# A change to a kernel

A Trainium2 kernel in Tile for eight cores. Each change is traced through the code before it is run; then its result is given, and at the end why.

## The reference

~~~python
import numpy as np
import jax
import jax.numpy as jnp
def _softmax(x, axis=-1):
    return jax.nn.softmax(x, axis=axis)
def _gelu(x):
    return jax.nn.gelu(x, approximate=True)
def _silu(x):
    return jax.nn.silu(x)
def _sigmoid(x):
    return jax.nn.sigmoid(x)
def _layernorm(x, axis=-1, eps=1e-05):
    m = jnp.mean(x, axis=axis, keepdims=True)
    v = jnp.var(x, axis=axis, keepdims=True)
    return (x - m) / jnp.sqrt(v + eps)
def _scatter_add(tgt, idx, src, axis=0):
    return tgt.at[idx].add(src)
def _segment_sum(src, seg, n):
    return jax.ops.segment_sum(src, seg, n)
kernel_name = 'mk_prb_d1_jaxref_r4_b4c94a'
def setup_float32(seed: int=0):
    np.random.seed(seed)
    _w = jnp.asarray
    def _L0_attn_setup():
        import jax, jax.numpy as jnp
        import numpy as np
        EMB = 256
        HEADS = 16
        HEAD_DIM = EMB // HEADS
        MAX_LEN = 250
        key = jax.random.key(0)
        ks = jax.random.split(key, 11)
        s = 0.02
        x = jax.random.normal(ks[0], (4, 256, EMB), dtype=jnp.float32)
        Wq = jax.random.normal(ks[1], (EMB, EMB), dtype=jnp.float32) * s
        bq = jnp.zeros((EMB,), dtype=jnp.float32)
        Wk = jax.random.normal(ks[2], (EMB, EMB), dtype=jnp.float32) * s
        bk = jnp.zeros((EMB,), dtype=jnp.float32)
        Wv = jax.random.normal(ks[3], (EMB, EMB), dtype=jnp.float32) * s
        bv = jnp.zeros((EMB,), dtype=jnp.float32)
        Wp = jax.random.normal(ks[4], (EMB, EMB), dtype=jnp.float32) * s
        bp = jnp.zeros((EMB,), dtype=jnp.float32)
        bias_table = jax.random.normal(ks[5], (2 * MAX_LEN - 1, HEADS), dtype=jnp.float32) * 0.02
        temperature = jnp.ones((1,), dtype=jnp.float32)
        return {'x': x, 'Wq': Wq, 'bq': bq, 'Wk': Wk, 'bk': bk, 'Wv': Wv, 'bv': bv, 'Wp': Wp, 'bp': bp, 'bias_table': bias_table, 'temperature': temperature}
    _L0_attn_in = _L0_attn_setup()
    def _L0_ffn_setup():
        import jax, jax.numpy as jnp
        import numpy as np
        def _binarize(w):
            alpha = jax.lax.stop_gradient(jnp.mean(jnp.abs(w), axis=1, keepdims=True))
            bw = alpha * jnp.sign(w)
            return w + jax.lax.stop_gradient(bw - w)
        key = jax.random.key(0)
        k1, k2, k3, k4, k5 = jax.random.split(key, 5)
        D, H = (256, 1024)
        x = jax.random.normal(k1, (64, 196, D), dtype=jnp.float32)
        w1 = jax.random.normal(k2, (H, D), dtype=jnp.float32) * 0.02
        b1 = jax.random.normal(k3, (H,), dtype=jnp.float32) * 0.02
        w2 = jax.random.normal(k4, (D, H), dtype=jnp.float32) * 0.02
        b2 = jax.random.normal(k5, (D,), dtype=jnp.float32) * 0.02
        return {'x': x, 'w1': w1, 'b1': b1, 'w2': w2, 'b2': b2}
    _L0_ffn_in = _L0_ffn_setup()
    _d = {'L0_attn_x': _L0_attn_in['x'], 'L0_attn_Wq': _L0_attn_in['Wq'], 'L0_attn_bq': _L0_attn_in['bq'], 'L0_attn_Wk': _L0_attn_in['Wk'], 'L0_attn_bk': _L0_attn_in['bk'], 'L0_attn_Wv': _L0_attn_in['Wv'], 'L0_attn_bv': _L0_attn_in['bv'], 'L0_attn_Wp': _L0_attn_in['Wp'], 'L0_attn_bp': _L0_attn_in['bp'], 'L0_attn_bias_table': _L0_attn_in['bias_table'], 'L0_attn_temperature': _L0_attn_in['temperature'], 'L0_ffn_w1': _L0_ffn_in['w1'], 'L0_ffn_b1': _L0_ffn_in['b1'], 'L0_ffn_w2': _L0_ffn_in['w2'], 'L0_ffn_b2': _L0_ffn_in['b2']}
    _x0 = _d['L0_attn_x']
    _d['L0_attn_x'] = jax.random.normal(jax.random.fold_in(jax.random.key(0), 1), (4, 2048, 256), dtype=_x0.dtype)
    del _x0
    return _d
def reference_float32(L0_attn_x, L0_attn_Wq, L0_attn_bq, L0_attn_Wk, L0_attn_bk, L0_attn_Wv, L0_attn_bv, L0_attn_Wp, L0_attn_bp, L0_attn_bias_table, L0_attn_temperature, L0_ffn_w1, L0_ffn_b1, L0_ffn_w2, L0_ffn_b2):
    def _L0_attn_ref(x, Wq, bq, Wk, bk, Wv, bv, Wp, bp, bias_table, temperature):
        import jax, jax.numpy as jnp
        import numpy as np
        EMB = 256
        HEADS = 16
        HEAD_DIM = EMB // HEADS
        MAX_LEN = 250
        B, N, C = x.shape
        H, D = (HEADS, C // HEADS)
        def split_heads(t):
            return t.reshape(B, N, H, D).transpose(0, 2, 1, 3)
        q = split_heads(x @ Wq + bq)
        k = split_heads(x @ Wk + bk)
        v = split_heads(x @ Wv + bv)
        energy = jnp.einsum('bhqd,bhkd->bhqk', q, k)
        pos = jnp.arange(N)
        rel = pos[:, None] - pos[None, :] + (N - 1)
        rel = jnp.clip(rel, 0, bias_table.shape[0] - 1)
        bias = bias_table[rel].transpose(2, 0, 1)
        energy = energy + bias[None]
        scaling = jnp.sqrt(jnp.float32(C))
        temp = jnp.clip(temperature[0], 0.1, 10.0)
        att = jax.nn.softmax(energy / (scaling * temp), axis=-1)
        out = jnp.einsum('bhqk,bhkd->bhqd', att, v)
        out = out.transpose(0, 2, 1, 3).reshape(B, N, C)
        return out @ Wp + bp
    def _L0_ffn_ref(x, w1, b1, w2, b2):
        import jax, jax.numpy as jnp
        import numpy as np
        def _binarize(w):
            alpha = jax.lax.stop_gradient(jnp.mean(jnp.abs(w), axis=1, keepdims=True))
            bw = alpha * jnp.sign(w)
            return w + jax.lax.stop_gradient(bw - w)
        bw1 = _binarize(w1)
        h = jnp.einsum('bsd,hd->bsh', x, bw1) + b1
        h = jax.nn.gelu(h, approximate=False)
        bw2 = _binarize(w2)
        out = jnp.einsum('bsh,dh->bsd', h, bw2) + b2
        return out
    x = L0_attn_x
    xn = _layernorm(x, axis=-1)
    x = x + _L0_attn_ref(xn, L0_attn_Wq, L0_attn_bq, L0_attn_Wk, L0_attn_bk, L0_attn_Wv, L0_attn_bv, L0_attn_Wp, L0_attn_bp, L0_attn_bias_table, L0_attn_temperature) + _L0_ffn_ref(xn, L0_ffn_w1, L0_ffn_b1, L0_ffn_w2, L0_ffn_b2)
    return x
_drawn_inputs = setup_float32
def setup_float32(seed=0):
    import zlib
    import numpy as np
    out = dict(_drawn_inputs(seed))
    spreads = {'L0_attn_bq': (0.0, 0.8),
     'L0_attn_bk': (0.0, 0.8),
     'L0_attn_bv': (0.0, 0.1),
     'L0_attn_bp': (0.0, 0.1)}
    factors = {'L0_attn_Wq': 8.0,
     'L0_attn_Wk': 8.0,
     'L0_attn_Wv': 8.0,
     'L0_attn_bias_table': 8.0,
     'L0_ffn_b1': 8.0,
     'L0_ffn_b2': 2.933}
    for name, (base, spread) in spreads.items():
        noise = np.random.default_rng([zlib.crc32(name.encode()), seed]).standard_normal(out[name].shape)
        drawn = base * np.exp(spread * noise) if base else spread * noise
        out[name] = jnp.asarray(drawn.astype(out[name].dtype))
    for name, factor in factors.items():
        out[name] = (out[name] * factor).astype(out[name].dtype)
    return out
def setup_inputs():
    return {k: jnp.asarray(v).astype(jnp.bfloat16) for k, v in setup_float32(0).items()}
def reference(**inputs):
    out = reference_float32(**{k: v.astype(jnp.float32) for k, v in inputs.items()})
    return jax.tree.map(lambda v: v.astype(jnp.bfloat16), out)
~~~

## The kernel

This version passes the check below. Lines that stand in the diff are not repeated here, as marked.

~~~python
# ... lines 1 to 4 stand in the diff
from contextlib import ExitStack
FP = mybir.dt.float32
BF = mybir.dt.bfloat16
ALU = mybir.AluOpType
ACTF = mybir.ActivationFunctionType
AX = mybir.AxisListType
ET = mybir.EngineType
NTOK = 2048
EMB = 256
NH = 16
NHG = 4
NT = 16
WLEN = 768
SLOTS = 3
# ... lines 19 to 25 stand in the diff
    nc = tc.nc
# ... lines 27 to 33 stand in the diff
    scr2 = nc.dram_tensor("bias_scr2", [NH, 512], BF)
# ... lines 35 to 41 stand in the diff
        ps_a = st.enter_context(tc.psum_pool(name="ps_a", bufs=1))
        ps_m = st.enter_context(tc.psum_pool(name="ps_m", bufs=1))
        st.enter_context(tc.manual_schedule(engines={ET.Activation, ET.PE, ET.DVE, ET.Pool}))
        nc.scalar.preload_act_table_set("natural_log_exp_and_others")
        xo = con.tile([128, NT, EMB], BF, name="xo")
        xv = ins["L0_attn_x"][0].rearrange("(i two p) c -> two p i c", two=2, p=128)
        own = xv[bass.ds(half, 1)].rearrange("o p i c -> (o p) i c")
        oth = xv[bass.ds(1 - half, 1)].rearrange("o p i c -> (o p) i c")
        nc.sync.dma_start(out=xo[:, 0:2], in_=own[:, 0:2])
        nc.sync.dma_start(out=xo[:, 2:4], in_=own[:, 2:4])
        wraw = {}
        def load_w(nm, eng):
            t = con.tile([128, 2, EMB], BF, name="raw" + nm)
            eng.dma_start(out=t[:], in_=ins["L0_attn_" + nm].rearrange("(k p) c -> p k c", p=128))
# ... lines 56 to 83 stand in the diff
            nc.gpsimd.memset(t[:], 0.0)
            wpad[nm] = t
        epsb = con.tile([128, 1], FP, name="epsb")
        nc.vector.memset(epsb[:], 1e-5)
        one1 = con.tile([1, 1], BF, name="one1")
# ... lines 89 to 98 stand in the diff
        bpb = con.tile([128, EMB], BF, name="bpb")
        b2b = con.tile([128, EMB], BF, name="b2b")
        b1b = con.tile([128, 8], BF, name="b1b")
        sc = con.tile([128, 1], FP, name="sc")
        bqk = con.tile([128, 3, NHG], FP, name="bqk")
# ... lines 104 to 109 stand in the diff
            for j in range(4):
                nc.sync.dma_start(out=wp_pad[32 * j:32 * j + 16, :, :], in_=wpv[j])
            nc.sync.dma_start(out=bpb[:], in_=ins["L0_attn_bp"][:].partition_broadcast(128))
            nc.sync.dma_start(out=b2b[:], in_=ins["L0_ffn_b2"][:].partition_broadcast(128))
            with nc.allow_non_contiguous_dma(reason="tiny"):
                nc.sync.dma_start(out=b1b[:], in_=ins["L0_ffn_b1"].rearrange("(t p) -> p t", p=128))
        mv = con.tile([128, NT, 2], FP, name="mv")
        rstd = con.tile([128, NT], FP, name="rstd")
        xnT = con.tile([128, 2, NTOK], BF, name="xnT")
# ... lines 119 to 142 stand in the diff
                nc.vector.tensor_copy(xnT[:, 0, cs], pt[:, 0, :])
# ... lines 144 to 160 stand in the diff
                for k in range(2):
                    nc.tensor.matmul(p[:, z, :], xnT[:, k, 128 * (i + z):128 * (i + z) + 128], wraw["Wv"][:, k, :], start=(k == 0), stop=(k == 1))
            nc.vector.tensor_copy(vt[:, i:i + 2, :, 0:16], p[:].rearrange("p z (h d) -> p z h d", d=16))
        biasT = con.tile([128, 4, NH, 128], BF, name="biasT")
        wext = con.tile([NH, WLEN], FP, name="wext")
# ... lines 166 to 172 stand in the diff
            nc.vector.tensor_copy(t498[:], pb[:, 498:499])
            nc.vector.tensor_scalar(whl[:, 0:499], pb[:, 0:499], t498[:], sc[0:NH, :], op0=ALU.subtract, op1=ALU.mult)
            nc.sync.dma_start(out=scr[:, :], in_=whl[:])
            nc.sync.dma_start(out=scr2[:, :], in_=whl[:, bass.ds(half * 256, 512)])
            sa, sb = scr[:, :], scr2[:, :]
            for blk in range(4):
                if blk < 2:
                    src = bass.AP(sa.tensor, 128 * (1 + 2 * blk), [[1, 128], [WLEN, NH], [1, 128]])
                else:
                    src = bass.AP(sb.tensor, 256 * (blk - 2), [[1, 128], [512, NH], [1, 128]])
                nc.sync.dma_start(out=biasT[:, blk], in_=src)
        alpha1 = con.tile([128, 8], FP, name="alpha1")
        b1 = con.tile([128, 8], FP, name="b1")
        w1T = con.tile([128, 2, 1024], BF, name="w1T")
        w2T = con.tile([128, 8, EMB], BF, name="w2T")
        al2 = con.tile([128, EMB], FP, name="al2")
        hT = con.tile([128, 8, 1024], BF, name="hT")
        base = con.tile([128, 8, EMB], FP, name="base")
        cb = con.tile([128, EMB], FP, name="cb")
        sg = w1p.tile([128, 8, EMB], BF, name="sg")
        sl = w1p.tile([128, 8, EMB], BF, name="sl")
# ... lines 194 to 229 stand in the diff
            for g in range(NHG):
                nc.tensor.matmul(pc[:], bvr[:, g, :], wp_pad[:, g, :], start=(g == 0), stop=(g == NHG - 1))
            nc.vector.tensor_add(cb[:], pc[:], bpb[:])
            nc.vector.tensor_add(cb[:], cb[:], b2b[:])
            for i in range(8):
                nc.gpsimd.tensor_tensor(base[:, i, :], xo[:, i, :], cb[:], op=ALU.add)
        def f_up(t):
            p = ps_s.tile([128, 2, 512], FP, name="S")
            for c in range(2):
# ... lines 239 to 251 stand in the diff
        units = []
        for bi, (q0, qw) in enumerate(QB):
            m = 512 // qw
            for g in range(NHG):
# ... lines 256 to 274 stand in the diff
            mine = ob[:, i0:i0 + n, :].rearrange("p i c -> p (i c)")
            every = dr.tile([128, 8, n * EMB], BF, name="every%d" % bi)
            with tc.collective(replica_groups=[list(range(8))], shared_outs=[every[:]], sems=1) as cc:
                (recv,) = cc.sems
                inc = cc.remote_dma_broadcast_einops(every[:], mine, remote_sem=recv, repeat="R p f -> S p R f")
# ... lines 280 to 301 stand in the diff
                for s, (bi, g, kg, j) in enumerate(tu):
                    q0, qw = QB[bi]
                    m = 512 // qw
                    if z >= m:
                        continue
                    r = slice(32 * j, 32 * j + 32)
                    kt = KORD[kg * m + z]
                    nc.tensor.matmul(S[:, s, z * qw:(z + 1) * qw], kT[r, g, 128 * kt:128 * kt + 128], qT[r, g, q0:q0 + qw], start=True, stop=True, tile_position=(32 * j, 0))
            for s, (bi, g, kg, j) in enumerate(tu):
                q0, qw = QB[bi]
                m = 512 // qw
                for z in range(m):
                    kt = KORD[kg * m + z]
                    for il in range(2):
                        if (kt, il) in BIAS and q0 <= 128 * il < q0 + qw:
                            a = z * qw + 128 * il - q0
                            nc.tensor.matmul(S[:, s, a:a + 128], flip[:], biasT[:, BIAS[(kt, il)], 4 * g + j, :], start=False, stop=True, skip_group_check=True)
            return S
        def emit_exp(tu, S):
            P = pp.tile([128, SLOTS, 512], BF, name="P")
# ... lines 322 to 352 stand in the diff
        pbias = ps_m.tile([128, 3, NHG], FP, name="M")
# ... lines 354 to 417 stand in the diff
~~~

## The check

Each version is built for the chip and then run in the instruction-level simulator with its race detector on. The run must end, and the outputs must be finite and agree with the reference within bounds. A version can fail by a data race, a semaphore race, a deadlock, NaN or inf, wrong values, a read of memory that it has not written, or a refusal by the build. The simulator fills memory that was never written with NaN and refuses most reads of bytes that still belong to an earlier tile. Tile gives a tile its slot at its first write; tiles of one tag take their slots in the order in which the code first writes them, while other ready work may be reordered; a deadlock over slots is found when the kernel is built. The race detector takes semaphore waits and drains, with what follows from them, as order. Queue order serves between TensorE's matmuls and transposes, except in the row-tile case below; on another engine it does not order a compute instruction's write after an earlier compute instruction's read, whatever the distance. It also counts as data races, when nothing orders them, two engines on one PSUM bank and 32-partition quadrant, reads included; two matmuls from different row tiles of one tiling mode into one bank and quadrant; and two Pool instructions in which different Q7 cores both read or both write the same 16 partitions, the cores being counted from each operand's start partition. A wait on an engine's compute instruction covers its earlier compute instructions. Most reads of SBUF or PSUM bytes last written under another tensor's name are refused, padding included.

## Change 1, to the kernel above

~~~diff
--- before.py
+++ after.py
@@ -1,4 +1,5 @@
 import numpy as np
+import ml_dtypes
 import concourse.bass as bass
 import concourse.tile as tile
 from concourse import mybir
@@ -19,7 +20,6 @@
 QB = [(0, 512), (512, 256), (768, 128), (896, 128)]
 KORD = [0, 1, 2, 3, 4, 5, 8, 9, 10, 11, 12, 13, 6, 7, 14, 15]
 BIAS = {(6, 0): 1, (7, 0): 0, (7, 1): 1, (14, 0): 3, (15, 0): 2, (15, 1): 3}
-GELU_AT = 41
 def input_shard_spec():
     return {"L0_attn_x": (("core_a", "core_b"), None, None)}
 def kernel(tc, ins, outs):
@@ -27,7 +27,7 @@
     out = outs[0]
     pid = nc.partition_id()
     half = pid % 2
-    ident_np = np.eye(128, dtype=np.float32)
+    ident_np = np.eye(128, dtype=np.float32).astype(ml_dtypes.bfloat16)
     ident_d = nc.inline_tensor(ident_np, name="ident_c")
     flip_d = nc.inline_tensor(np.ascontiguousarray(ident_np[::-1]), name="flip_c")
     scr = nc.dram_tensor("bias_scr", [NH, WLEN], BF)
@@ -35,7 +35,7 @@
     with ExitStack() as st:
         con = st.enter_context(tc.sbuf_pool(name="con", bufs=1))
         wk = st.enter_context(tc.sbuf_pool(name="wk", bufs=2))
-        pp = st.enter_context(tc.sbuf_pool(name="pp", bufs=4))
+        pp = st.enter_context(tc.sbuf_pool(name="pp", bufs=5))
         w1p = st.enter_context(tc.sbuf_pool(name="w1p", bufs=1))
         dr = st.enter_context(tc.tile_pool(name="dr", bufs=1, space=bass.MemoryType.DRAM))
         ps_s = st.enter_context(tc.psum_pool(name="ps_s", bufs=2))
@@ -56,28 +56,23 @@
             wraw[nm] = t
         load_w("Wk", nc.scalar)
         load_w("Wq", nc.scalar)
-        identf = con.tile([128, 128], FP, name="identf")
-        nc.scalar.dma_start(out=identf[:], in_=ident_d[:, :])
+        ident = con.tile([128, 128], BF, name="ident")
+        nc.scalar.dma_start(out=ident[:], in_=ident_d[:, :])
         brow = con.tile([1, 3, NH, 32], BF, name="brow")
         nc.gpsimd.memset(brow[:], 0.0)
         nc.gpsimd.memset(brow[:, 1, :, 16:17], 1.0)
         tmp1 = con.tile([128, 1], BF, name="tmp1")
         with nc.allow_non_contiguous_dma(reason="padded bias rows"):
-            for k, nm in enumerate(("bq", "bk")):
+            nc.scalar.dma_start(out=tmp1[:], in_=ins["L0_attn_temperature"][:].partition_broadcast(128))
+            for k, nm in enumerate(("bq", "bk", "bv")):
                 nc.sync.dma_start(out=brow[:, k, :, 0:16], in_=ins["L0_attn_" + nm].rearrange("(o h d) -> o h d", o=1, d=16))
-            nc.sync.dma_start(out=tmp1[:], in_=ins["L0_attn_temperature"][:].partition_broadcast(128))
             nc.sync.dma_start(out=xo[:, 4:8], in_=own[:, 4:8])
             load_w("Wv", nc.sync)
-            nc.sync.dma_start(out=brow[:, 2, :, 0:16], in_=ins["L0_attn_bv"].rearrange("(o h d) -> o h d", o=1, d=16))
         nc.sync.dma_start(out=xo[:, 8:12], in_=oth[:, 0:4])
         tab = con.tile([128, 4, NH], BF, name="tab")
-        nc.gpsimd.memset(tab[:], 0.0)
         tv = ins["L0_attn_bias_table"]
-        nc.sync.dma_start(out=tab[:, 0:3, :], in_=tv[0:384, :].rearrange("(k p) h -> p k h", p=128))
-        nc.sync.dma_start(out=tab[0:115, 3, :], in_=tv[384:499, :])
         nc.sync.dma_start(out=xo[:, 12:16], in_=oth[:, 4:8])
-        flipf = con.tile([128, 128], FP, name="flipf")
-        nc.sync.dma_start(out=flipf[:], in_=flip_d[:, :])
+        flip = con.tile([128, 128], BF, name="flip")
         wpad = {}
         for nm in ("Wk", "Wq"):
             t = con.tile([128, 2, NH, 32], BF, name="pad" + nm)
@@ -89,10 +84,10 @@
         nc.vector.memset(one1[:], 1.0)
         ones = con.tile([128, 128], BF, name="ones")
         nc.vector.memset(ones[:], 1.0 / 1024.0)
+        wz = con.tile([128, 512], BF, name="wz")
+        nc.vector.memset(wz[:], 0.0)
         vt = con.tile([128, NT, NH, 32], BF, name="vt")
         nc.gpsimd.memset(vt[:, 0:4, :, 16:32], 1.0)
-        flip = con.tile([128, 128], BF, name="flip")
-        ident = con.tile([128, 128], BF, name="ident")
         wp_pad = con.tile([128, NHG, EMB], BF, name="wp_pad")
         w1n = con.tile([128, 8, EMB], BF, name="w1n")
         w2n = con.tile([128, 2, 1024], BF, name="w2n")
@@ -104,6 +99,9 @@
         bqs = con.tile([128, NHG], FP, name="bqs")
         bv_b = con.tile([128, NHG], BF, name="bv_b")
         def later_loads():
+            nc.sync.dma_start(out=tab[:, 0:3, :], in_=tv[0:384, :].rearrange("(k p) h -> p k h", p=128))
+            nc.sync.dma_start(out=tab[0:115, 3, :], in_=tv[384:499, :])
+            nc.sync.dma_start(out=flip[:], in_=flip_d[:, :])
             nc.sync.dma_start(out=w1n[:], in_=ins["L0_ffn_w1"].rearrange("(t p) c -> p t c", p=128))
             nc.sync.dma_start(out=w2n[:], in_=ins["L0_ffn_w2"].rearrange("(t p) c -> p t c", p=128))
             wpv = ins["L0_attn_Wp"].rearrange("(g j d) c -> j d g c", j=4, d=16)
@@ -119,24 +117,27 @@
         kT = con.tile([128, NHG, NTOK], BF, name="kT")
         qT = con.tile([128, NHG, 1024], BF, name="qT")
         xns = {}
-        def st_tile(i):
-            bs = wk.tile([128, 6], FP, name="bs")
-            nc.vector.bn_stats(bs[:], xo[:, i, :])
-            nc.vector.bn_aggr(mv[:, i, :], bs[:])
-        def ln_rstd(c):
-            s = slice(4 * c, 4 * c + 4)
+        def stats(i0, n):
+            bs = [wk.tile([128, 6], FP, name="bs%d" % k) for k in range(n)]
+            for k in range(n):
+                nc.vector.bn_stats(bs[k][:], xo[:, i0 + k, :])
+                if k:
+                    nc.vector.bn_aggr(mv[:, i0 + k - 1, :], bs[k - 1][:])
+            nc.vector.bn_aggr(mv[:, i0 + n - 1, :], bs[n - 1][:])
+        def ln_rstd(i0, n):
+            s = slice(i0, i0 + n)
             nc.scalar.activation(rstd[:, s], mv[:, s, 1], ACTF.Ln, bias=epsb[:])
             nc.scalar.activation(rstd[:, s], rstd[:, s], ACTF.Exp, scale=-0.5)
-        def ln_apply(c):
-            xns[c] = wk.tile([128, 4, EMB], BF, name="xn")
-            for z in range(4):
+        def ln_apply(c, zs, eng):
+            if c not in xns:
+                xns[c] = wk.tile([128, 4, EMB], BF, name="xn")
+            for z in zs:
                 i = 4 * c + z
-                eng = nc.vector if (c == 0 and z != 3) else nc.gpsimd
                 eng.tensor_scalar(xns[c][:, z, :], xo[:, i, :], mv[:, i, 0:1], rstd[:, i:i + 1], op0=ALU.subtract, op1=ALU.mult)
         def transp(c, pool, nm, split=False):
             pt = pool.tile([128, 2, 512], BF, name=nm)
-            for k in range(2):
-                for z in range(4):
+            for z in range(4):
+                for k in range(2):
                     nc.tensor.transpose(pt[:, k, 128 * z:128 * z + 128], xns[c][:, z, 128 * k:128 * k + 128], ident[:])
             cs = slice(512 * c, 512 * c + 512)
             if split:
@@ -144,17 +145,17 @@
                 nc.scalar.copy(xnT[:, 1, cs], pt[:, 1, :])
             else:
                 nc.vector.tensor_copy(xnT[:, :, cs], pt[:])
-        def proj_mm(p, nm, c, g):
+        def proj_mm(p, nm, g, cs):
             for k in range(2):
-                nc.tensor.matmul(p, wpad[nm][:, k, 4 * g:4 * g + 4, :].rearrange("p h d -> p (h d)"), xnT[:, k, 512 * c:512 * c + 512], start=(k == 0), stop=(k == 1))
-        def proj_k(c, g):
-            p = ps_m.tile([128, 512], FP, name="M")
-            proj_mm(p[:], "Wk", c, g)
-            nc.vector.tensor_scalar_add(kT[:, g, 512 * c:512 * c + 512], p[:], bqk[:, 1, g:g + 1])
-        def proj_q(c, g):
-            p = ps_m.tile([128, 512], FP, name="M")
-            proj_mm(p[:], "Wq", c, g)
-            nc.vector.tensor_scalar(qT[:, g, 512 * c:512 * c + 512], p[:], bqk[:, 0, g:g + 1], sc[:], op0=ALU.add, op1=ALU.mult)
+                nc.tensor.matmul(p, wpad[nm][:, k, 4 * g:4 * g + 4, :].rearrange("p h d -> p (h d)"), xnT[:, k, cs], start=(k == 0), stop=(k == 1))
+        def proj_k(g, a, w):
+            p = ps_m.tile([128, w], FP, name="M")
+            proj_mm(p[:], "Wk", g, slice(a, a + w))
+            nc.vector.tensor_scalar_add(kT[:, g, a:a + w], p[:], bqk[:, 1, g:g + 1])
+        def proj_q(g, a, w):
+            p = ps_m.tile([128, w], FP, name="M")
+            proj_mm(p[:], "Wq", g, slice(a, a + w))
+            nc.vector.tensor_scalar(qT[:, g, a:a + w], p[:], bqk[:, 0, g:g + 1], sc[:], op0=ALU.add, op1=ALU.mult)
         def proj_v(i):
             p = ps_m.tile([128, 2, EMB], FP, name="M")
             for z in range(2):
@@ -166,7 +167,6 @@
         whl = con.tile([NH, WLEN], BF, name="whl")
         t498 = con.tile([NH, 1], FP, name="t498")
         def bias_prep():
-            nc.vector.tensor_copy(flip[:], flipf[:])
             pb = ps_m.tile([NH, 512], BF, name="M")
             for k in range(4):
                 nc.tensor.transpose(pb[:, 128 * k:128 * k + 128], tab[:, k, :], ident[:])
@@ -194,36 +194,42 @@
         w2r = w1p.tile([128, 8, EMB], BF, name="w2r")
         bvr = con.tile([128, NHG, 128], BF, name="bvr")
         def f_alpha(z):
-            s = slice(2 * z, 2 * z + 2)
-            nc.vector.tensor_reduce(alpha1[:, s], w1n[:, s, :], axis=AX.X, op=ALU.add, apply_absolute_value=True)
-            if z == 3:
+            nc.vector.tensor_reduce(alpha1[:, z:z + 1], w1n[:, z, :], axis=AX.X, op=ALU.add, apply_absolute_value=True)
+            if z == 7:
                 nc.vector.tensor_scalar_mul(alpha1[:], alpha1[:], 1.0 / EMB)
                 nc.vector.tensor_copy(b1[:], b1b[:])
         def f_sign(dst, src, z):
-            s = slice(4 * z, 4 * z + 4)
+            s = slice(2 * z, 2 * z + 2)
             nc.vector.tensor_scalar(sg[:, s, :], src[:, s, :], 0.0, None, op0=ALU.is_gt)
             nc.vector.tensor_scalar(sl[:, s, :], src[:, s, :], 0.0, None, op0=ALU.is_lt)
             nc.vector.tensor_sub(dst[:, s, :], sg[:, s, :], sl[:, s, :])
         def f_w1t(q):
-            pt = ps_m.tile([128, 2, 512], BF, name="M")
+            pt = ps_m.tile([128, 2, 256], BF, name="M")
             for k in range(2):
-                for t in range(4):
-                    nc.tensor.transpose(pt[:, k, 128 * t:128 * t + 128], sg[:, 4 * q + t, 128 * k:128 * k + 128], ident[:])
-            nc.vector.tensor_copy(w1T[:, :, 512 * q:512 * q + 512], pt[:])
+                for t in range(2):
+                    nc.tensor.transpose(pt[:, k, 128 * t:128 * t + 128], sg[:, 2 * q + t, 128 * k:128 * k + 128], ident[:])
+            nc.vector.tensor_copy(w1T[:, :, 256 * q:256 * q + 256], pt[:])
         def f_w2t(q):
-            pt = ps_m.tile([128, 4, EMB], BF, name="M")
-            for t in range(4):
+            pt = ps_m.tile([128, 2, EMB], BF, name="M")
+            for t in range(2):
                 for d in range(2):
-                    nc.tensor.transpose(pt[:, t, 128 * d:128 * d + 128], w2n[:, d, 128 * (4 * q + t):128 * (4 * q + t) + 128], ident[:])
-            nc.vector.tensor_copy(w2r[:, 4 * q:4 * q + 4, :], pt[:])
+                    nc.tensor.transpose(pt[:, t, 128 * d:128 * d + 128], w2n[:, d, 128 * (2 * q + t):128 * (2 * q + t) + 128], ident[:])
+            nc.vector.tensor_copy(w2r[:, 2 * q:2 * q + 2, :], pt[:])
         def f_abs(z):
-            s = slice(4 * z, 4 * z + 4)
+            s = slice(2 * z, 2 * z + 2)
             nc.vector.tensor_mul(sg[:, s, :], w2T[:, s, :], w2r[:, s, :])
-        def f_al2():
-            pa = ps_m.tile([128, EMB], FP, name="M")
-            for t in range(8):
-                nc.tensor.matmul(pa[:], ones[:], sg[:, t, :], start=(t == 0), stop=(t == 7))
-            nc.vector.tensor_copy(al2[:], pa[:])
+        part = {}
+        def piece(key, n, z, shape, mm, done):
+            if z == 0:
+                part[key] = ps_m.tile(shape, FP, name="M")
+            mm(part[key], z)
+            if z == n - 1:
+                done(part.pop(key))
+        def f_al2(z):
+            def mm(p, z):
+                for t in (2 * z, 2 * z + 1):
+                    nc.tensor.matmul(p[:], ones[:], sg[:, t, :], start=(t == 0), stop=(t == 7))
+            piece("al2", 4, z, [128, EMB], mm, lambda p: nc.vector.tensor_copy(al2[:], p[:]))
         def f_cb():
             nc.vector.tensor_copy(bvr[:], bv_b[:].unsqueeze(2).to_broadcast([128, NHG, 128]))
             pc = ps_m.tile([128, EMB], FP, name="M")
@@ -239,13 +245,15 @@
                 for k in range(2):
                     nc.tensor.matmul(p[:, c, :], w1T[:, k, 128 * t:128 * t + 128], xnT[:, k, 512 * c:512 * c + 512], start=(k == 0), stop=(k == 1))
             nc.scalar.activation(hT[:, t, :].rearrange("p (c f) -> p c f", c=2), p[:], ACTF.Gelu, bias=b1[:, t:t + 1], scale=alpha1[:, t:t + 1])
-        def f_down(i):
-            p = ps_m.tile([128, EMB], FP, name="M")
-            for t in range(8):
-                nc.tensor.matmul(p[:], hT[:, t, 128 * i:128 * i + 128], w2T[:, t, :], start=(t == 0), stop=(t == 7))
-            yb = wk.tile([128, EMB], FP, name="yb")
-            nc.vector.tensor_mul(yb[:], p[:], al2[:])
-            nc.vector.tensor_add(base[:, i, :], base[:, i, :], yb[:])
+        def f_down(i, z):
+            def mm(p, z):
+                for t in (2 * z, 2 * z + 1):
+                    nc.tensor.matmul(p[:], hT[:, t, 128 * i:128 * i + 128], w2T[:, t, :], start=(t == 0), stop=(t == 7))
+            def done(p):
+                yb = wk.tile([128, EMB], FP, name="yb")
+                nc.vector.tensor_mul(yb[:], p[:], al2[:])
+                nc.gpsimd.tensor_tensor(base[:, i, :], base[:, i, :], yb[:], op=ALU.add)
+            piece("down", 4, z, [128, EMB], mm, done)
         attT = con.tile([128, NHG, 1024], BF, name="attT")
         ob = con.tile([128, 8, EMB], BF, name="ob")
         mask = [16 + (i % 16) for i in range(32)]
@@ -256,19 +264,28 @@
                 for kg in range(NT // m):
                     for j in range(4):
                         units.append((bi, g, kg, j))
-        tiles = [units[i:i + SLOTS] for i in range(0, len(units), SLOTS)]
+        nb0 = NHG * NT * 4
+        tiles = [units[i:min(i + SLOTS, nb0)] for i in range(0, nb0, SLOTS)]
+        gelu_at = len(tiles)
+        tiles += [units[i:i + SLOTS] for i in range(nb0, len(units), SLOTS)]
         state = {}
         fill = []
-        dfill = []
+        ofill = []
+        vfill = []
         def norm_piece(bi, g, accs, den, a, w):
             q0, qw = QB[bi]
             nc.vector.reciprocal(den[:, a:a + w], den[:, a:a + w])
             nc.vector.tensor_mul(attT[:, g, q0 + a:q0 + a + w], accs[:, a:a + w], den[:, a:a + w])
-        def out_tile(i):
-            p = ps_m.tile([128, EMB], FP, name="M")
-            for g in range(NHG):
-                nc.tensor.matmul(p[:], attT[:, g, 128 * i:128 * i + 128], wp_pad[:, g, :], start=(g == 0), stop=(g == NHG - 1))
-            nc.vector.tensor_add(ob[:, i, :], p[:], base[:, i, :])
+            if g == NHG - 1 and a + w == qw:
+                for i in range(q0 // 128, (q0 + qw) // 128):
+                    for z in range(2):
+                        ofill.append(lambda i=i, z=z: out_tile(i, z))
+                ofill.append(lambda: send_block(bi))
+        def out_tile(i, z):
+            def mm(p, z):
+                for g in (2 * z, 2 * z + 1):
+                    nc.tensor.matmul(p[:], attT[:, g, 128 * i:128 * i + 128], wp_pad[:, g, :], start=(g == 0), stop=(g == NHG - 1))
+            piece("out", 2, z, [128, EMB], mm, lambda p: nc.vector.tensor_add(ob[:, i, :], p[:], base[:, i, :]))
         def send_block(bi):
             q0, qw = QB[bi]
             i0, n = q0 // 128, qw // 128
@@ -280,22 +297,30 @@
                 cc.wait_inc(recv, inc, acquire=[every[:]])
             ov = out.rearrange("b (i two p) c -> p b two i c", two=2, p=128)
             ev = every[:].rearrange("p (b two) (i c) -> p b two i c", two=2, c=EMB)
-            for b in range(4):
-                for t in range(2):
-                    nc.sync.dma_start(out=ov[:, b, t, i0:i0 + n, :], in_=ev[:, b, t])
+            for t in range(2):
+                eng = nc.scalar if (bi == len(QB) - 1 and t) else nc.sync
+                if n == 1:
+                    eng.dma_start(out=ov[:, :, t, i0], in_=ev[:, :, t, 0])
+                else:
+                    for b in range(4):
+                        eng.dma_start(out=ov[:, b, t, i0:i0 + n, :], in_=ev[:, b, t])
         def finish_head_group(bi, g):
             q0, qw = QB[bi]
             acc = state.pop((bi, g))
             accs = wk.tile([128, 512], FP, name="accs")
+            den = wk.tile([128, 512], FP, name="den")
             nc.vector.tensor_copy(accs[:, 0:qw], acc[:, 0:qw])
-            den = wk.tile([128, 512], FP, name="den")
             nc.vector.stream_shuffle(den[:, 0:qw], accs[:, 0:qw], mask)
-            for a in range(0, qw, 128):
-                dfill.append(lambda a=a: norm_piece(bi, g, accs, den, a, 128))
-            if g == NHG - 1:
-                for i in range(q0 // 128, (q0 + qw) // 128):
-                    dfill.append(lambda i=i: out_tile(i))
-                dfill.append(lambda: send_block(bi))
+            if bi == len(QB) - 1 and g == NHG - 1:
+                nc.scalar.activation(den[:, 0:qw], den[:, 0:qw], ACTF.Ln)
+                nc.scalar.activation(den[:, 0:qw], den[:, 0:qw], ACTF.Exp, scale=-1.0)
+                nc.vector.tensor_mul(attT[:, g, q0:q0 + qw], accs[:, 0:qw], den[:, 0:qw])
+                for z in range(2):
+                    out_tile(q0 // 128, z)
+                send_block(bi)
+                return
+            for a in range(0, qw, 64):
+                vfill.append(lambda a=a: norm_piece(bi, g, accs, den, a, 64))
         def emit_S(tu):
             S = ps_s.tile([128, SLOTS, 512], FP, name="S")
             for z in range(4):
@@ -322,31 +347,30 @@
             n = len(tu)
             nc.scalar.activation(P[:, 0:n, :], S[:, 0:n, :], ACTF.Exp)
             return P
-        def emit_AV(tu, P):
-            for key in sorted(set(u[:2] for u in tu)):
-                bi, g = key
-                q0, qw = QB[bi]
-                m = 512 // qw
-                if key not in state:
-                    state[key] = ps_a.tile([128, 512], FP, name="acc")
-                acc = state[key]
-                for z in range(m):
-                    for s, (ub, ug, kg, j) in enumerate(tu):
-                        if (ub, ug) != key:
-                            continue
-                        n = kg * m + z
-                        nc.tensor.matmul(acc[32 * j:32 * j + 32, 0:qw], vt[:, KORD[n], 4 * g + j, :], P[:, s, z * qw:(z + 1) * qw], start=(n == 0), stop=(n == NT - 1), tile_position=(0, 32 * j))
-                if any(u[:2] == key and u[2] == NT // m - 1 and u[3] == 3 for u in tu):
-                    finish_head_group(bi, g)
-        for i in range(4):
-            st_tile(i)
-        ln_rstd(0)
+        def emit_AV(key, tu, P):
+            bi, g = key
+            q0, qw = QB[bi]
+            m = 512 // qw
+            if key not in state:
+                state[key] = ps_a.tile([128, 512], FP, name="acc")
+            acc = state[key]
+            for z in range(m):
+                for s, (ub, ug, kg, j) in enumerate(tu):
+                    if (ub, ug) != key:
+                        continue
+                    n = kg * m + z
+                    nc.tensor.matmul(acc[32 * j:32 * j + 32, 0:qw], vt[:, KORD[n], 4 * g + j, :], P[:, s, z * qw:(z + 1) * qw], start=(n == 0), stop=(n == NT - 1), tile_position=(0, 32 * j))
+            if any(u[:2] == key and u[2] == NT // m - 1 and u[3] == 3 for u in tu):
+                finish_head_group(bi, g)
+                return True
+            return False
+        warm = ps_m.tile([128, 512], FP, name="M")
+        for _ in range(12):
+            nc.tensor.matmul(warm[:], ones[:], wz[:], start=True, stop=True)
         for nm in ("Wk", "Wq"):
             nc.scalar.copy(wpad[nm][:, :, :, 0:16], wraw[nm][:].rearrange("p k (h d) -> p k h d", d=16))
-        nc.vector.tensor_copy(ident[:], identf[:])
-        st_tile(4)
-        ln_apply(0)
-        transp(0, ps_s, "S", split=True)
+        stats(0, 4)
+        ln_rstd(0, 4)
         nc.vector.tensor_scalar(sc[:], tmp1[:], 0.1, 10.0, op0=ALU.max, op1=ALU.min)
         nc.vector.reciprocal(sc[:], sc[:])
         nc.vector.tensor_scalar_mul(sc[:], sc[:], 1.0 / 16.0)
@@ -354,64 +378,92 @@
         for k in range(3):
             for g in range(NHG):
                 nc.tensor.matmul(pbias[:, k, g:g + 1], brow[:, k, 4 * g:4 * g + 4, :].rearrange("o h d -> o (h d)"), one1[:], start=True, stop=True)
+        ln_apply(0, range(4), nc.vector)
         nc.vector.tensor_copy(bqk[:], pbias[:])
+        nc.vector.tensor_scalar_mul(bqs[:], bqk[:, 0, :], sc[:])
+        transp(0, ps_s, "S", split=True)
         nc.vector.tensor_copy(bv_b[:], pbias[:, 2, :])
-        nc.vector.tensor_scalar_mul(bqs[:], bqk[:, 0, :], sc[:])
         pk = ps_s.tile([128, SLOTS, 512], FP, name="S")
-        proj_mm(pk[:, 0, :], "Wk", 0, 0)
-        proj_mm(pk[:, 1, :], "Wq", 0, 0)
-        for i in range(5, 8):
-            st_tile(i)
-        nc.vector.tensor_scalar_add(kT[:, 0, 0:512], pk[:, 0, :], bqk[:, 1, 0:1])
-        nc.scalar.activation(qT[:, 0, 0:512], pk[:, 1, :], ACTF.Identity, bias=bqs[:, 0:1], scale=sc[:])
-        ln_rstd(1)
-        ln_apply(1)
-        nc.gpsimd.memset(vt[:, 4:16, :, 16:32], 1.0)
-        nc.gpsimd.memset(wp_pad[:], 0.0)
-        nc.gpsimd.memset(whl[:], 0.0)
+        proj_mm(pk[:, 1, :], "Wq", 0, slice(0, 512))
+        proj_mm(pk[:, 0, :], "Wk", 0, slice(0, 512))
+        stats(4, 2)
+        nc.scalar.activation(qT[:, 0, 0:256], pk[:, 1, 0:256], ACTF.Identity, bias=bqs[:, 0:1], scale=sc[:])
+        nc.vector.tensor_scalar(qT[:, 0, 256:512], pk[:, 1, 256:512], bqk[:, 0, 0:1], sc[:], op0=ALU.add, op1=ALU.mult)
+        nc.scalar.activation(kT[:, 0, 0:128], pk[:, 0, 0:128], ACTF.Identity, bias=bqk[:, 1, 0:1])
+        nc.vector.tensor_scalar_add(kT[:, 0, 128:512], pk[:, 0, 128:512], bqk[:, 1, 0:1])
+        stats(6, 2)
+        nc.gpsimd.memset(tab[:], 0.0)
         later_loads()
-        fill += [lambda: proj_v(0), lambda: transp(1, ps_m, "M"), lambda: proj_v(2), lambda: proj_k(1, 0),
-                 bias_prep, lambda: proj_v(4), lambda: transp(2, ps_m, "M"), lambda: proj_k(2, 0),
-                 lambda: proj_v(8), lambda: proj_v(10), lambda: transp(3, ps_m, "M"), lambda: proj_k(3, 0),
-                 lambda: proj_v(12), lambda: proj_v(14), lambda: proj_v(6)]
+        def dve_pool_apply(c, nd):
+            ln_apply(c, range(nd), nc.vector)
+            ln_apply(c, range(nd, 4), nc.gpsimd)
+        def late_memsets():
+            nc.gpsimd.memset(vt[:, 4:16, :, 16:32], 1.0)
+            nc.gpsimd.memset(wp_pad[:], 0.0)
+            nc.gpsimd.memset(whl[:], 0.0)
+        slot = {
+            0: [lambda: ln_rstd(4, 4), lambda: dve_pool_apply(1, 1), lambda: proj_v(0), lambda: stats(8, 1)],
+            1: [late_memsets, lambda: proj_v(2), lambda: stats(9, 3)],
+            2: [lambda: ln_rstd(8, 4), lambda: dve_pool_apply(2, 1)],
+            3: [lambda: transp(1, ps_m, "M"), lambda: stats(12, 1)],
+            4: [lambda: proj_k(0, 512, 512), lambda: stats(13, 1)],
+            5: [lambda: proj_v(4), lambda: stats(14, 2)],
+            6: [lambda: transp(2, ps_m, "M"), bias_prep],
+            7: [lambda: proj_k(0, 1024, 512), lambda: ln_rstd(12, 4), lambda: dve_pool_apply(3, 1)],
+            8: [lambda: proj_v(8)], 9: [lambda: proj_v(10)],
+            10: [lambda: transp(3, ps_m, "M")], 11: [lambda: proj_k(0, 1536, 512)],
+            12: [lambda: proj_v(12)], 13: [lambda: proj_v(6)], 14: [lambda: proj_v(14)],
+        }
         def kq(g):
-            return [lambda c=c: proj_k(c, g) for c in range(4)] + [lambda: proj_q(0, g)]
-        fill += kq(1)
-        fill += [lambda: f_sign(sg, w1n, 0), lambda: f_sign(sg, w1n, 1), lambda: f_w1t(0), lambda: f_w1t(1)]
-        fill += [lambda z=z: f_alpha(z) for z in range(4)]
-        fill += [lambda: f_w2t(0), lambda: f_w2t(1), lambda: f_sign(w2T, w2r, 0), lambda: f_sign(w2T, w2r, 1),
-                 lambda: f_abs(0), lambda: f_abs(1), f_al2, f_cb] + kq(2)
-        fill2 = [lambda i=i: f_down(i) for i in range(8)] + kq(3) + [lambda g=g: proj_q(1, g) for g in range(4)]
-        prev = None
+            return [lambda c=c: proj_k(g, 256 * c, 256) for c in range(8)] + [lambda c=c: proj_q(g, 256 * c, 256) for c in range(2)]
+        kq1 = kq(1)
+        fill += kq1[8:] + kq1[:8]
+        fill += [lambda q=q: f_w1t(q) for q in range(4)] + kq(2)
+        fill += [lambda q=q: f_w2t(q) for q in range(4)] + kq(3)
+        late = [lambda z=z: f_al2(z) for z in range(4)] + [f_cb]
+        fill += [lambda g=g, c=c: proj_q(g, 256 * c, 256) for g in range(4) for c in (2, 3)] + late
+        vfill += [lambda z=z: f_sign(sg, w1n, z) for z in range(4)]
+        vlate = [lambda z=z: f_alpha(z) for z in range(8)]
+        vlate2 = [lambda z=z: f_sign(w2T, w2r, z) for z in range(4)] + [lambda z=z: f_abs(z) for z in range(4)]
+        fill2 = [lambda i=i, z=z: f_down(i, z) for i in range(8) for z in range(4)]
+        pend = []
         for t, tu in enumerate(tiles):
-            if t == GELU_AT:
+            if t == gelu_at:
+                while pend:
+                    emit_AV(*pend.pop(0)[1:])
                 while fill:
                     fill.pop(0)()
-                for u in range(2):
-                    f_up(u)
-                emit_AV(*prev)
-                prev = None
-                for u in range(2, 8):
+                for u in range(8):
                     f_up(u)
                 fill += fill2
             S = emit_S(tu)
-            if prev is not None:
-                emit_AV(*prev)
-            if fill:
-                fill.pop(0)()
-            if t == 1:
-                for i in range(8, 12):
-                    st_tile(i)
-            if t == 4:
-                for i in range(12, 16):
-                    st_tile(i)
-            if t in (3, 6):
-                ln_rstd(2 + (t == 6))
-                ln_apply(2 + (t == 6))
-            if dfill and (len(fill) == 0 or t % 2):
-                dfill.pop(0)()
+            for fn in slot.get(t, []):
+                if fn is slot[t][0] and t in (0, 2):
+                    fn()
             P = emit_exp(tu, S)
-            prev = (tu, P)
-        emit_AV(*prev)
-        while dfill:
-            dfill.pop(0)()
+            if t == 30:
+                vfill += vlate
+            if t == 52:
+                vfill += vlate2
+            closing = any(p[0] <= t - 2 and p[1] != pend[0][1] for p in pend) if pend else False
+            if t >= 12 and vfill and not closing:
+                vfill.pop(0)()
+            done = False
+            while pend and pend[0][0] <= t - 2 and not (done and pend[0][1] not in state):
+                done = emit_AV(*pend.pop(0)[1:]) or done
+            for fn in slot.get(t, []):
+                if not (fn is slot[t][0] and t in (0, 2)):
+                    fn()
+            if t >= 15:
+                for q in (ofill, fill):
+                    if q and not (q is fill and part.get("out")) and not (q is ofill and ("down" in part)):
+                        q.pop(0)()
+                        break
+            for key in sorted(set(u[:2] for u in tu)):
+                pend.append((t, key, tu, P))
+        while pend:
+            emit_AV(*pend.pop(0)[1:])
+            while vfill:
+                vfill.pop(0)()
+            while ofill:
+                ofill.pop(0)()
~~~

### Trace

1. The diff, hunk by hunk.
   - Import `ml_dtypes`; the constant `GELU_AT = 41` goes; `ident_np` becomes bf16.
   - `pp` goes from 4 to 5 bufs, 3072 B more per partition.
   - `ident` and `flip` are loaded directly as bf16 and `identf`/`flipf` go; the `tmp1` load moves to the Activation queue; the `tab` memset and loads and the `flip` load move to `later_loads`; `wz` (1024 B) is new.
   - `stats`, `ln_rstd(i0, n)`, `ln_apply(c, zs, eng)`, and the transpose loop order; `proj_k`/`proj_q` take an offset and a width.
   - Weight-prep helpers are cut into smaller pieces. `piece` keeps a ps_m tile of tag `M` open across several calls (`al2`, `down`, `out`).
   - `tiles` is split at `nb0`; the lists `ofill` and `vfill` replace `dfill`.
   - `norm_piece` now queues the out tiles; `send_block` uses fewer DMAs; the last group normalises with Ln and Exp.
   - `emit_AV` works per key; warm-up matmuls are added; the prologue is reordered.
   - The main loop has `slot`, `pend` two tiles behind, and a new order of fillers.

2. Operands and first writers. Is `flip` written before its use? `nc.sync.dma_start(out=flip[:], in_=flip_d[:, :])` is issued in `later_loads`, before any `emit_S`. `tab` is memset immediately before `later_loads`, so rows 115..127 of column block 3 are zero. `ident` is loaded at the top. `wz` and `ones` are memset before the warm matmuls. All closed by those lines.

3. PSUM sharing. `pk[:, 1, 0:256]` is read by ScalarE and `pk[:, 1, 256:512]` by VectorE, in one bank. The Trainium skill's PSUM page counts two readers on one bank and quadrant as a collision. Both reads are of one Tile tensor, and Tile serialises two engines on one bank of a tensor, so this closes. ps_s takes 2x3 banks, ps_a 1 and ps_m 1, making 8.

4. K and V for block 0, group 0. Tile t holds units 3t..3t+2, and unit 4kg+j has kt = KORD[kg].
   - kt=4 is unit 16, tile 5; `proj_k(0, 512, 512)` is in slot 4. kt=8 is unit 24, tile 8; `proj_k(0, 1024, 512)` is in slot 7. kt=12 is unit 40, tile 13; its projection is in slot 11.
   - AV of tile t is emitted at t+2 or later. kt=8 is needed at 10 (`proj_v(8)` in slot 8), kt=12 at 15 (slot 12), kt=6 at 18 (slot 13).
   - Bias begins at unit 48, tile 16, after `bias_prep` in slot 6. Closed.
   - Statistics 8 to 11 come at t=0 and 1, with `ln_rstd(8, 4)` at t=2; 12 to 15 come at t=3..5, with `ln_rstd(12, 4)` at t=7. `xn` with 2 bufs: chunk 2 reuses chunk 0's slot after `transp(0)`, and chunk 3 reuses chunk 1's after slot 3. Closed.

5. The fillers before the GELU phase. `nb0` = 4\*16\*4 = 256, so tiles 0..85 belong to block 0 and `gelu_at` = 86. `fill` has 10+4+10+4+10+8+5 = 51 items, popped at t=15..65. Group 1 starts in tile 21, when its q pieces (t=15, 16) and k pieces 0..3 (t=17..20) are out; later k pieces also precede their use.
   - `f_sign(sg, w1n, z)` runs at t=12..15, before `f_w1t` at t=25..28.
   - Group 1's AV closes at t=44, its eight pieces run at t=45..52, and `vlate2` runs at t=53..60. The first `f_al2` is at t=61, after `f_abs(3)` at t=60. Closed.

6. Can the open `M` tile deadlock the single ps_m slot? The guard is `not (q is fill and part.get("out")) and not (q is ofill and ("down" in part))`. `al2` has no guard of its own, but `ofill` receives entries only after group 3 of block 0, and `while fill:` drains all of `al2` at t=86 first. The accs and den slots (2 bufs) need a group's pieces emitted before the second next group closes; block 0's pieces end at t=31, 52, about 73 and 93, so the closings at 65, 86 and 98 each find the slots free. No deadlock from this.

7. Is `f_down(i)` emitted before `out_tile(i)`, which reads `base[:, i, :]`? At t=86, `pend` is drained, group 3 of block 0 closes, and eight `norm_piece` calls (512/64) enter `vfill`. `fill += fill2` then sets 32 entries, four per token tile.
   - `vfill` was empty before, and `closing` stays false while `pend` holds only key (1, 0), that is up to tile 96. One piece is popped at each of t=86..93.
   - `fill` pops at the same time: t=86..89 gives `f_down(0, 0..3)`, t=90..92 gives `f_down(1, 0..2)`.
   - At t=93 the last piece meets `if g == NHG - 1 and a + w == qw:` and pushes out tiles 0..3, two pieces each, then `send_block(0)`: nine entries.
   - Still at t=93, `"down" in part` holds, so `ofill` is skipped and `f_down(1, 3)` runs, popping `down` out of `part`.

8. From t=94, `for q in (ofill, fill):` tests `ofill` first, and `break` ends the loop after one pop. `part` no longer has `down`, and nothing from `fill` can open it again while `ofill` is non-empty. The nine entries therefore go at t=94..102:
   - t=94, 95: `out_tile(0)`, with `f_down(0)` complete.
   - t=96, 97: `out_tile(1)`, with `f_down(1)` complete.
   - t=98, 99: `out_tile(2)`. `f_down(2, 0)` has not been emitted.
   - t=100, 101: `out_tile(3)`. `f_down(3, 0)` has not been emitted.
   - t=102: `send_block(0)`.
   `f_down(2, ...)` begins only at t=103.

9. What does `base[:, 2, :]` hold at t=99? `f_cb` wrote `xo + cb`: the residual, the two output biases and the projected v bias. The FFN product `p * al2` is added only in the `done` of `f_down`. `tensor_add(ob[:, i, :], p[:], base[:, i, :])` thus forms ob for token tiles 2 and 3 without the FFN product. Tile orders the later Pool write of `base` after this read, so there is no race; `base` was fully written, so there is no unwritten read. The result is finite and already sent.

10. Is the missing term small? With w1 rows of mean absolute value near 0.016 over 256 normalised inputs, h has a spread near 0.26, plus b1 near 0.16. GELU gives about 0.17 rms, and 1024 signed terms with alpha near 0.016 give roughly 0.09 rms per output. Against outputs near 1, this is far above bf16 rounding, on two of the eight token tiles of every core's half.

11. The remaining blocks. `f_down(2..7)` takes t=103..126. Block 1 closes at t=130, so its out tiles 4 and 5, and those of blocks 2 and 3, see a complete `base`. The last group calls `out_tile` directly; by then `fill` and the earlier `ofill` entries are empty, and its `vfill` predecessors are drained after the previous AV in the closing `while pend:`. Ln and Exp act on positive sums, since `vt[..., 16:32]` is 1.0.

12. Weighing. Steps 2 to 6 show no build refusal, deadlock or race. Steps 7 to 9 are fixed by the emission order under the manual schedule and occur on every run: token tiles 2 and 3 of each core lose the FFN product because `ofill` outranks `fill`. The forecast is finite but wrong output. The remaining doubt is how wide the check's bounds are.

Verdict before the run: it gives wrong values (chance of passing: 6 in 100).

### Result

The version gave wrong values.

~~~text
AssertionError: relative error 1.238104e-01 > 2e-2
assert 0.12381036001965925 < 0.02
~~~

## Trying a fix

The message gives an output-wide relative error of 0.1238 against 0.02. Steps 7 to 9 find one source: `ofill` outranks `fill`, so token tiles 2 and 3 read `base` before `f_down`. The printed code holds a second one. `later_loads()` copies Wp into `wp_pad`; `late_memsets`, in slot 1, then writes `nc.gpsimd.memset(wp_pad[:], 0.0)`. Tile keeps that order, so Wp is zero when `f_cb` and `out_tile` use it, and every output loses its attention term. The change moved this memset behind the loads. The message does not divide the error between the two. A repair has to zero the padding before the load and emit all 32 `f_down` pieces before any out tile. `vt` columns 16:32 and `whl` are written elsewhere only in disjoint columns or later, so their memsets may stay.

~~~diff
--- before.py
+++ after.py
@@ -394,4 +394,5 @@
         stats(6, 2)
         nc.gpsimd.memset(tab[:], 0.0)
+        nc.gpsimd.memset(wp_pad[:], 0.0)
         later_loads()
         def dve_pool_apply(c, nd):
@@ -400,5 +401,4 @@
         def late_memsets():
             nc.gpsimd.memset(vt[:, 4:16, :, 16:32], 1.0)
-            nc.gpsimd.memset(wp_pad[:], 0.0)
             nc.gpsimd.memset(whl[:], 0.0)
         slot = {
@@ -456,5 +456,5 @@
                     fn()
             if t >= 15:
-                for q in (ofill, fill):
+                for q in (fill, ofill):
                     if q and not (q is fill and part.get("out")) and not (q is ofill and ("down" in part)):
                         q.pop(0)()
~~~

The Wp load now follows the zeroing. With `fill` first, the 32 pieces go at t=86..117 and block 0's nine `ofill` entries at t=118..126, before block 1 closes at t=130. Before t=86 `ofill` is empty, so nothing else moves. No `out` tile is open while `fill` holds entries, so the one ps_m slot stays safe, and no space is added. What remains is a third value fault or a race in the new order. Chance of passing: 88 in 100.

The patched version passed the check.

The pass confirms that the two moves together suffice; neither was run alone, so the shares of 0.1238 stay open, and the patched version was not run on a chip. From the code, both cure. The swap gives up an early `send_block(0)`: it moves from t=102 to t=126, since out tiles 0..3 also queue behind `f_down(4)` to `f_down(7)`, which they do not need. The try's statement that a repair has to emit all 32 `f_down` pieces before any out tile is too strict: `out_tile(i)` needs only the four pieces of `f_down(i)`.

## Why change 1 failed

Tile preserves the order in which the code writes and reads a tile. It cannot know that a memset was meant to precede a load, or that a read of `base` was meant to follow an addition. Both faults are therefore free of races, and a chip would give wrong values too: it would execute the same ordered writes and reads.

Before the change, the `wp_pad` memset stood ahead of `later_loads()`. `GELU_AT = 41`, with one whole `f_down` per tile, finished all eight by t=48, long before block 0 closed.

The trace in hindsight. The outcome was reached by one of two causes. Steps 7 to 9 found the out tiles read too early, and their tile numbers recount correctly. The zeroing of `wp_pad` was missed: step 2 checked `tab` and `flip` but never set `late_memsets` against `later_loads`.

Step 9 is false in "the projected v bias": `wp_pad` is zero by then, so that term is zero. Step 11 is false in "drained after the previous AV in the closing `while pend:`": the pieces of (3, 2) are popped at t=168 and 169, inside the main loop, since that group closes at t=167. Step 6 is false in "drains all of `al2` at t=86": by step 5's own count the four `al2` pieces go at t=61..64 and `fill` is empty after t=65, so that loop finds nothing; the conclusion stands. Step 1 puts the `tab` memset in `later_loads`; it stands just before the call, as step 2 says.

Step 10 is a rough estimate; the check's metric is not printed. The failing run settles only that the two faults together exceed the bound, not that the missing FFN product alone would, and the patched version mends both at once.

To carry over. When a memset or a load is moved into a deferred helper, list every writer of that tile in the new emission order; when work queues are re-prioritised, step both queues by index until each consumer's producer is out.
